# A change to a kernel

A Trainium2 kernel in raw Bass. Each change is traced through the code before it is run; then its result is given, and at the end why.

## The inputs

The reference program's inputs, by name, type and shape:

~~~text
x: float32 [8192, 64]
adj: float32 [8192, 8192]
L0_gnn_W: float32 [2, 128, 64]
L1_gnn_weight: float32 [64, 64]
L1_gnn_bias: float32 [64]
L2_gnn_u: float32 [8192, 64]
L3_gnn_W: float32 [64, 128]
~~~

## The kernel

This version passes the check below. Parts that the changes do not touch are left out, as marked.

~~~python
import concourse.bass as bass
from concourse import mybir
from contextlib import ExitStack
N = 8192
F = 64
P = 128
BLOCK = 512
NB = N // BLOCK
TPB = BLOCK // P
SQUARE = 32
QUARTERS = P // SQUARE
SQUARES = BLOCK // SQUARE
HALF = BLOCK // 2
NT = N // P
SWEEPS = 5
GROUP = 4
NGROUPS = NT // GROUP
X_LOADS = ((0, 0, 4), (1, 4, 8), (3, 8, 16))
SLOT = TPB * BLOCK
SHARED = 5
RING = 8
SLOTS = SHARED + RING
TURN = (14, 15)
FILL_UP = {2: (6, 7, 8, 9, 10, 11, 12, 13), 4: (7, 8, 9, 10, 11, 12, 13)}
FILLS = {2: (1, 1, 3, 1, 1, 1), 4: (3, 1, 2, 1, 0, 0)}
FILL_DOWN = (1, 3, 4, 5, 6, 2, 7, 8, 9)
REUSED_WITHIN = 12
RETAINED = ((NB - 1, NB - 4), (NB - 1, NB - 3), (NB - 1, NB - 2), (NB - 1, NB - 1), (NB - 2, NB - 2))
FILL_LAST = tuple((NB - 1, j) for j in range(NB - 5, NB))
DEGREES_AT = {11: (12, 16), 7: (8, 12), 3: (4, 8), 0: (1, 4)}
DEGREES_LAST = (0, 1)
SHARE = 1.0
TOGETHER = 2
READY_AT = 4
SEVEN_SWEEPS = (2, 3)
SEVENS_OVER = 7
PLAIN_FIRST = 3
SEVENS_BEFORE_PLAIN = 2
PLAIN_END = {(3, NB - 1): 3}
SUMS = 2
COLUMNS = 14
EPS = 1e-5
P_DROP = 0.1
WITH_OWN_OPERAND = (1, 2, 5)
FIRST_CONSTS = 2
LATER_CONSTS = 6
CONSTS_AT = 3
class Row:
    def __init__(self, r):
        self.r = r
        self.sweep = r // NB + 1
        at = r % NB
        upwards = self.sweep in (2, 4, 5)
        self.i = i = NB - 1 - at if upwards else at
        self.half = (self.sweep - 1) % 2
        self.own = self.sweep in WITH_OWN_OPERAND
        self.single = {1: [*range(i + 1, NB), i], 3: [] if i else [i], 5: [*range(i, -1, -1)]}.get(self.sweep, [])
        self.double = {1: [*range(max(0, i - 2), i)], 2: [*range(NB - 1, i, -1)], 3: [*range(i)], 4: [*range(NB - 1, i, -1)]}\
            .get(self.sweep, [])
        self.sevens = []
        if self.sweep in SEVEN_SWEEPS and len(self.double) > SEVENS_OVER:
            first, end = PLAIN_FIRST, len(self.double) - PLAIN_END.get((self.sweep, i), 1)
            between = first + SEVENS_BEFORE_PLAIN
            self.sevens = [j for n, j in enumerate(self.double) if first <= n < end and n != between]
ROWS = [Row(r) for r in range(SWEEPS * NB)]
ROW_OF = {(row.sweep, row.i): row for row in ROWS}
class Block:
    def __init__(self, number, row, j, kind, first, last):
        self.number, self.row, self.j, self.kind, self.first, self.last = number, row, j, kind, first, last
        self.seven = kind == "double" and j in row.sevens
def make_plan():
    plan, count = [], [0]
    def extend(steps):
        for step in steps:
            if callable(step):
                step()
            else:
                plan.append(step)
    def blocks(row, js, kind, at=None):
        for n, j in enumerate(js):
            extend((at or {}).get(n, []))
            whole = {"single": row.single, "double": row.double}.get(kind, js)
            plan.append(("block", Block(count[0], row, j, kind, j == whole[0], j == whole[-1])))
            count[0] += 1
        extend((at or {}).get(len(js), []))
    def late(sweep, i, js, taken=True):
        blocks(ROW_OF[sweep, i], js, "late")
        taking = ("added", plan[-1][1])
        if taken:
            plan.append(taking)
        return taking
    def early(i, js):
        blocks(ROW_OF[1, i], js, "early")
        plan.append(("added_both", plan[-1][1]))
    def row_of(row, post_at, hoisted=False, between=None):
        n_single = 0 if hoisted else len(row.single)
        total = n_single + len(row.double)
        before = [("post", ROWS[row.r - 1])] if row.r % NB or row.sweep == SWEEPS else []
# ... lines 99 to 121 left out
    def upwards(sweep, between=None):
        bottom, before = ROW_OF[sweep, NB - 1], ROW_OF[sweep - 1, NB - 1]
        fill = [*FILL_UP[sweep]]
        fills = FILLS[sweep]
        def fill_with(n, taken=True):
            takings = []
            for _ in range(n):
                i = fill.pop()
                takings.append(late(sweep, i, [i], taken))
            return takings
# ... lines 132 to 168 left out
    def downwards(row):
        if row.sweep == 3 and row.i >= 1 and row.i - 1 not in FILL_UP[4] and row.i - 1 not in TURN:
            late(4, row.i - 1, [row.i - 1])
    for row in ROWS[:NB]:
# ... lines 173 to 215 left out
    for row in ROWS[2 * NB + 3: 3 * NB]:
# ... lines 217 to 221 left out
    def of_sweep_5(i, n):
        done = i + 1 if n >= READY_AT else i + 2
        def some():
            due[0] += 1 / SHARE
            ready = {k: [j for j in js if j >= done and (k, j) not in FILL_LAST] for k, js in open_blocks.items()}
            while due[0] >= TOGETHER and any(ready.values()):
                k = max(ready, key=lambda k: (min(len(ready[k]), TOGETHER), max([0, *ready[k]]), k))
                js = ready.pop(k)[:TOGETHER]
                due[0] -= len(js)
                open_blocks[k] = [j for j in open_blocks[k] if j not in js]
                late(SWEEPS, k, js)
        def own():
            known = [low for at, (low, _) in DEGREES_AT.items() if at > i or at == i and n > 2]
            if known and n in (3, 5, 7) and unturned and unturned[0].i >= max(done, min(known)):
                plan.append(("turn", unturned.pop(0)))
        return [some, own]
    upwards(4, of_sweep_5)
    unposted = [ROWS[4 * NB - 1]]
    for row in ROWS[4 * NB:]:
        row.single = open_blocks[row.i]
        steps = []
        if row.i == NB - 1 or row.i == NB - 2 or row.i % 2:
            steps = [("post", of) for of in unposted]
            unposted = []
        unposted.append(row)
        if len(row.single) == 1:
            blocks(row, row.single, "single")
            plan.append(("first", row))
            plan.extend(steps)
        else:
            blocks(row, row.single, "single", {1: steps})
            plan.append(("first", row))
        if row.i == 15:
            plan.append(("close_upper", row))
        if row.i == 14:
            plan.append(("degree", row))
        if row.i == 13:
            plan.extend(("scale", of) for of in unturned)
        if row.i == 9:
            plan.extend(("turn", of) for of in unturned)
        if row.i == 5:
            plan.extend(("turn_rest", of) for of in unturned)
    for row in unposted:
        plan.append(("post", row))
    return plan
def with_sevens(plan):
    every = [b for what, b in plan if what == "block" and b.seven]
    columns = {(b.row.sweep, b.j) for b in every}
    rows = [row for row in ROWS if row.sevens]
    steps, made = [], 0
    for what, of in plan:
        steps.append((what, of))
        if what == "post" and (of.sweep, of.i) in columns:
            steps.append(("combine", of))
        elif what == "block" and of.seven:
            n = every.index(of)
            of_row = [b for b in every if b.row is of.row]
            if of is of_row[-1]:
                steps.append(("mix", of.row))
            following = every[n + SUMS:n + SUMS + 1]
            if of is not of_row[-1] and following and following[0].row is of.row:
                steps.append(("sums7", following[0]))
        elif of in rows and what == ("post" if of.r % NB == NB - 1 else "doubles"):
            steps.append(("mixed", of))
    return with_first_sums(steps, every)
def with_first_sums(steps, every):
    rows = [row for row in ROWS if row.sevens]
    firsts = {row.r: [b for b in every if b.row is row][:SUMS] for row in rows}
    out = []
    for what, of in steps:
        out.append((what, of))
        if what == "mixed" and of.r + 1 in firsts:
            out.extend(("sums7", b) for b in firsts[of.r + 1])
        elif what == "block" and of.kind == "double" and of.first and of.row in rows and of.row.r - 1 not in firsts:
            out.extend(("sums7", b) for b in firsts[of.row.r])
    return out
def used(row, kind, plan):
    return next(b.number for what, b in plan if what == "block" and b.row is row and b.kind == kind and b.last) + 1
PLAN = with_sevens(make_plan())
BLOCKS = [block for what, block in PLAN if what == "block"]
ADDED = [last for what, last in PLAN if what in ("added", "added_both")]
LOWER_BLOCKS = [b for b in BLOCKS if b.row.sweep == 1 and b.kind != "late" and b.j <= b.row.i]
UPPER_BLOCKS = [b for b in BLOCKS if b.row.sweep == 4 and b.kind == "double"]
DEGREE_BLOCKS = LOWER_BLOCKS + UPPER_BLOCKS
LOWER_OF = {i: [b for b in LOWER_BLOCKS if b.row.i == i] for i in range(NB)}
UPPER_OF = {i: [b for b in UPPER_BLOCKS if b.row.i == i] for i in range(NB)}
PARTS = 2
DEGREE_GROUPS = [*DEGREES_AT.values(), DEGREES_LAST]
def folded_with(rows):
    order = [("lower", b.row.i) for b in LOWER_BLOCKS if b is LOWER_OF[b.row.i][-1]]
    order += [("upper", b.row.i) for b in UPPER_BLOCKS if b is UPPER_OF[b.row.i][-1]]
    return max(n + 1 for n, (_, i) in enumerate(order) if rows[0] <= i < rows[1])
def degree_group(row):
    if row.sweep == SWEEPS:
        return len(DEGREE_GROUPS) - 1
    return [*DEGREES_AT].index(row.i)
class Load:
    def __init__(self, first):
        self.uses, self.slot, self.turn = [first], None, None
def make_loads():
    loads, of, latest = [], [], {}
    for b in BLOCKS:
        at = b.row.i, b.j
        load = latest.get(at)
        near = load and b.number - load.uses[-1].number <= REUSED_WITHIN
        if load and not load.uses[0].seven and (near or b.row.sweep == SWEEPS and at in RETAINED):
            load.uses.append(b)
        else:
            load = latest[at] = Load(b)
            loads.append(load)
        of.append(load)
    return loads, of
def place_loads(loads):
    opened = max(b.number for b in BLOCKS if b.seven)
    free = {slot: -1 if slot >= SHARED else opened for slot in range(SLOTS)}
    turns = {slot: 0 for slot in range(SLOTS)}
    for load in loads:
        first = load.uses[0].number
        slot = min((slot for slot in free if free[slot] < first), key=lambda slot: (free[slot], slot))
        load.slot, load.turn = slot, turns[slot]
        turns[slot] += 1
        free[slot] = load.uses[-1].number
LOADS, LOAD_OF = make_loads()
place_loads(LOADS)
SEVEN_ROWS = [row for row in ROWS if row.sevens]
SEVEN_BLOCKS = [b for b in BLOCKS if b.seven]
COMBINED = [(row.sweep, row.i) for what, row in PLAN if what == "combine"]
def sums_place(sweep, j):
    return sorted({j for s, j in COMBINED if s == sweep}).index(j)
def rows_with_doubles(r):
    return sum(bool(row.double) for row in ROWS[: r + 1])
def rows_with_first(r):
    return sum(bool(row.single or not row.double) for row in ROWS[: r + 1])
def turned_by_tensor(row):
    return row.sweep == 2 and row.i == NB - 1
def closed_by_tensor(row):
    return row.sweep != 4 or row.i > NB - 4
def posts(r):
    return sum(closed_by_tensor(row) for row in ROWS[: r + 1])
def rows_turned_back(r):
    return sum(not closed_by_tensor(row) for row in ROWS[: r + 1])
def rows_with_own(r):
    return sum(turned_by_tensor(row) for row in ROWS[: r + 1])
def rows_in_squares(r):
    return sum(row.own and not turned_by_tensor(row) for row in ROWS[: r + 1])
def added_to(row):
    return max([n + 1 for n, last in enumerate(ADDED) if last.row is row], default=0)
SPARE = [("spare", 0), ("spare", 1)]
SINGLE = [("single_acc", 0), ("single_acc", 1)]
IDLE_FOR = 24
def make_places():
    singles = {bank: [] for bank in SINGLE}
    for n, (what, of) in enumerate(PLAN):
# ... lines 375 to 380 left out
    place_of, before, last, first = {}, {}, {}, None
    for n, (what, of) in enumerate(PLAN):
# ... lines 383 to 406 left out
        before[key] = [last[bank][1]] if bank in last else []
        last[bank] = (n, use)
    return place_of, before
PLACE_OF, USED_BEFORE = make_places()
def make_begun():
    begun, fresh, held_over, count = set(), set(), {}, 0
    for what, of in PLAN:
        if what in ("added", "added_both"):
# ... lines 415 to 426 left out
FRESH, HELD_OVER = make_begun()
def gnn_kernel(nc, adj, x, w_both, w_own, bias, u, identity, ones, out):
    f32 = mybir.dt.float32
    ALU = mybir.AluOpType
    ACT = mybir.ActivationFunctionType
    ctx = ExitStack()
    with ctx:
        def sb(name, shape):
            return ctx.enter_context(nc.sbuf_tensor(name, shape, f32))
        def bank(name):
            return ctx.enter_context(nc.psum_tensor(name, [P, BLOCK], f32))
        def sem(name):
            return ctx.enter_context(nc.semaphore(name))
# ... lines 440 to 443 left out
        sums, both = single_acc
        store = sb("store", [P, SLOTS * SLOT])
        operand = sb("operand", [P, NT, 2 * F])
        partial = sb("partial", [P, NB, BLOCK])
        resid = sb("resid", [P, NT, F])
        w_stack = sb("w_stack", [P, SWEEPS, F])
        bias_sb = sb("bias_sb", [P, F])
        ident = sb("ident", [P, P])
        fold_sb = sb("fold_sb", [P, P])
        lane = sb("lane", [P, SQUARE])
        stack = sb("stack", [P, 2, BLOCK])
        scaled = sb("scaled", [P, 2, TPB, F])
        deg_part = sb("deg_part", [P, 2 * BLOCK])
        deg_quarter = sb("deg_quarter", [P, PARTS, NB, SQUARES])
        deg_plus = sb("deg_plus", [P, NB, TPB])
        rdeg = sb("rdeg", [P, NT])
        keep = sb("keep", [P, TPB, F])
        for_layer = sb("for_layer", [P, 2, TPB, F])
        tanh_out = for_layer
        u_in = for_layer
        centred = sb("centred", [P, GROUP, F])
        by_node = sb("by_node", [P, TPB, F])
        stats = sb("stats", [P, 2, GROUP, 6])
        moments = sb("moments", [P, 2, GROUP, 2])
        sd = sb("sd", [P, 2, GROUP])
        rsd = sb("rsd", [P, GROUP])
        eps = sb("eps", [P, 1])
        banks = {"spare": spare, "single_acc": single_acc}
        def bank_of(key):
            name, n = PLACE_OF[key]
            return banks[name][n]
        mixing = scaled[:, :, :, :].rearrange("p s t f -> p (s t f)")
        def inside(at, *dims):
            base = store[:, at:at + 1]
            return bass.AP(base.tensor, base.offset, [base.ap[0], *([step, count] for step, count in dims), [1, HALF]])
        def sums_at(b):
            return SEVEN_BLOCKS.index(b) % SUMS * 3 * BLOCK
        def block_sums(b):
            at = sums_at(b)
            return inside(at, (BLOCK, 2)), inside(at + HALF, (BLOCK, 2)), inside(at + 2 * BLOCK, (HALF, 2))
        def operand_sums(sweep, j):
            at = SUMS * 3 * BLOCK + sums_place(sweep, j) * 4 * 2 * F
            return [store[:, at + n * 2 * F:at + (n + 1) * 2 * F].rearrange("p (t f) -> p t f", t=2) for n in range(4)]
        def below(i):
            return store[:, i * BLOCK:(i + 1) * BLOCK]
        loaded = [sem(f"loaded{i}") for i in range(SLOTS)]
        x_loaded = [sem(f"x_loaded{i}") for i in range(len(X_LOADS))]
        first_consts = sem("first_consts")
        later_consts = sem("later_consts")
# ... lines 493 to 495 left out
        blocks_used = sem("blocks_used")
# ... lines 497 to 507 left out
        step = sem("step")
# ... lines 509 to 527 left out
        mix_done = sem("mix_done")
        sevens_taken = sem("sevens_taken")
        weights_cleared = sem("weights_cleared")
        def data_of(b):
            at = LOAD_OF[b.number].slot * SLOT
            return store[:, at:at + SLOT]
        def wait_loaded(wait_ge, b):
            load = LOAD_OF[b.number]
            wait_ge(loaded[load.slot], 16 * (load.turn + 1))
        def wait_saved(wait_ge, r):
            first = rows_with_doubles(min(r, NB - 1))
            if r < NB and first:
                wait_ge(partial_added, first)
            if r >= NB and rows_with_doubles(r) > first:
                wait_ge(partial_saved, rows_with_doubles(r) - first)
        def wait_partial(wait_ge, row):
            if row.sweep == 1:
                return
            before = ROW_OF[row.sweep - 1, row.i]
            if before.double:
                wait_saved(wait_ge, before.r)
            if before.sevens:
                wait_ge(sevens_taken, SEVEN_ROWS.index(before) + 1)
        def wait_operand(wait_ge, sweep, j):
            if sweep == 1:
                wait_ge(first_ready, j * TPB // GROUP + 1)
            elif sweep == 2:
                wait_ge(tanh_ready, ROW_OF[1, j].r + 1)
            else:
                wait_ge(norm_ready, ROW_OF[sweep - 1, j].r + 1 - NB)
        def tiles(i):
            return slice(i * TPB, (i + 1) * TPB)
        def half_of(half):
            return slice(half * F, (half + 1) * F)
        def nodes_of(half):
            return slice(half * HALF, (half + 1) * HALF)
        block = ctx.enter_context(nc.Block())
        @block.sync
        def _(sp):
            last_in = {}
            for n, load in enumerate(LOADS):
                b = load.uses[0]
                for piece, (at, first, end) in enumerate(X_LOADS):
                    if at == n:
                        cut = slice(first * GROUP, end * GROUP)
                        sp.dma_start(resid[:, cut, :], x[:, cut, :]).then_inc(x_loaded[piece], 16)
                old = last_in.get(load.slot)
                if old:
                    sp.wait_ge(blocks_used, old.uses[-1].number + 1)
                    for use in old.uses:
                        if use in DEGREE_BLOCKS:
                            sp.wait_ge(deg_added, DEGREE_BLOCKS.index(use) + 1)
                elif load.slot < SHARED:
                    sp.wait_ge(blocks_used, SEVEN_BLOCKS[-1].number + 1)
                last_in[load.slot] = load
                sp.dma_start(store[:, load.slot * SLOT:(load.slot + 1) * SLOT], adj[b.row.i, b.j])\
                    .then_inc(loaded[load.slot], 16)
        @block.gpsimd
        def _(pool):
            pool.memset(w_stack[:, 2:4, :], 0.0).then_inc(weights_cleared, 1)
            pool.memset(deg_quarter[:, 1:], 0.0).then_inc(deg_cleared, 1)
            for row in ROWS:
                if row.sweep == 3:
                    pool.wait_ge(norm_ready, row.r - 1 - NB)
                    pool.dma_start(u_in[:, row.r % 2], u[:, tiles(row.i), :]).then_inc(u_loaded[row.r % 2], 16)
        @block.tensor
        def _(pe):
            waited = {}
            def wait_new(semaphore, value):
                if waited.get(semaphore.name, 0) < value:
                    waited[semaphore.name] = value
                    pe.wait_ge(semaphore, value)
            def tiles_of(b):
                return data_of(b).rearrange("p (t i) -> p t i", t=TPB)
            def one_product(b, acc):
                stream = tiles_of(b)
                for t in range(TPB):
                    for h in range(2):
                        last = nc.tensor.matmul(
                            acc[half_of(h), 0:HALF], operand[:, b.j * TPB + t, half_of(b.row.half)],
                            stream[:, t, nodes_of(h)], start=b.first and t == 0, stop=b.last and t == TPB - 1)
                return last
            def single(b):
                if b.first:
                    wait_place(("single", b.row.r))
                return one_product(b, single_acc[b.row.r % 2])
            def wait_place(key):
                for what, of in USED_BEFORE[key]:
                    if what == "added":
                        wait_new(added_taken, ADDED.index(of) + 1)
                    elif what == "turn":
                        wait_new(own_ready, rows_with_own(of.r))
                    elif what == "single":
                        wait_new(first_taken, rows_with_first(of.r))
                    elif what == "seven":
                        wait_new(sevens_taken, SEVEN_ROWS.index(of) + 1)
                    else:
                        wait_new(deg_taken, degree_group(of) + 1)
            def two_products(b, acc):
                stream = tiles_of(b)
                for t in range(TPB):
                    for half in range(2):
                        last = nc.tensor.matmul(
                            acc[half_of(half), :], operand[:, b.j * TPB + t, half_of(half)], stream[:, t, :],
                            start=b.first and t == 0, stop=b.last and t == TPB - 1)
                return last
# ... lines 634 to 657 left out
            def double(b):
                if b.seven:
                    return seven_products(b)
                if b.first and rows_with_doubles(b.row.r - 2):
                    wait_new(sums_ready, rows_with_doubles(b.row.r - 2))
                    wait_saved(wait_new, b.row.r - 2)
                return two_products(b, double_acc[b.row.r % 2])
            group_bank = [None]
            def early_or_late(b):
                if b.first:
                    wait_place(b.number)
                    group_bank[0] = bank_of(b.number)
                return (two_products if b.kind == "early" else one_product)(b, group_bank[0])
            def turn(row):
                wait_new(later_consts, 16 * LATER_CONSTS)
                wait_operand(wait_new, row.sweep, row.i)
                wait_place(("turn", row.r))
                acc = bank_of(("turn", row.r))
                for k in range(2):
                    for h in range(2):
                        t = 2 * h + k
                        last = nc.tensor.matmul(acc[half_of(h), k * P:(k + 1) * P], operand[:, row.i * TPB + t, half_of(row.half)], ident[:, :], start=True, stop=True)
                last.then_inc(turned, 1)
# ... lines 681 to 714 left out
            def degrees(row):
                first, end = DEGREE_GROUPS[degree_group(row)]
                wait_new(fold_made, 1)
                wait_new(deg_cleared, 1)
                wait_new(deg_squared, folded_with((first, end)))
                wait_place(("degree", row.r))
                acc = bank_of(("degree", row.r))
                for part in range(PARTS):
                    last = nc.tensor.matmul(acc[:, 0:(end - first) * SQUARES], fold_sb[:, :],
                                            deg_quarter[:, part, first:end].rearrange("p i b -> p (i b)"), start=part == 0, stop=part == PARTS - 1)
                last.then_inc(deg_summed, 1)
            for what, of in PLAN:
                if what == "block":
                    wait_operand(wait_new, of.row.sweep, of.j)
                    if of.kind in ("double", "early"):
                        wait_operand(wait_new, of.row.sweep + 1, of.j)
                    wait_loaded(wait_new, of)
                    multiply = {"single": single, "double": double, "early": early_or_late, "late": early_or_late}
                    multiply[of.kind](of).then_inc(blocks_used, 1)
                elif what == "turn" and turned_by_tensor(of):
                    turn(of)
                elif what == "post" and closed_by_tensor(of):
                    post(of)
                elif what == "degree":
                    degrees(of)
        @block.scalar
        def _(act):
            deviations = [0]
            def deviation(n, slot):
                deviations[0] += 1
                act.wait_ge(var_ready, deviations[0])
                nc.scalar.activation(sd[:, slot, 0:n], moments[:, slot, 0:n, 1], ACT.Sqrt, bias=eps[:, 0:1]).then_inc(sd_ready, 1)
            def scale_own(row):
                wait_operand(act.wait_ge, row.sweep, row.i)
                act.wait_ge(deg_taken, 1 + next(n for n, (first, end) in enumerate(DEGREE_GROUPS) if first <= row.i < end))
                if row.r >= (SWEEPS - 1) * NB + 2:
                    act.wait_ge(squares_ready, rows_in_squares(row.r - 2))
                for t in range(TPB):
                    last = nc.scalar.activation(scaled[:, row.r % 2, t], operand[:, row.i * TPB + t, half_of(row.half)],
                                                ACT.Copy, scale=deg_plus[:, row.i, t:t + 1])
                last.then_inc(own_scaled, 1)
            act.wait_ge(eps_set, 1)
            for g in range(2):
                deviation(GROUP, g % 2)
            act.wait_ge(weights_cleared, 1)
            upper, lower = half_of(0), half_of(1)
            act.dma_start(w_stack[upper, 0, :], w_both[upper, 0, :]).then_inc(first_consts, 16)
            act.dma_start(w_stack[lower, 0, :], w_own[upper, 0, :]).then_inc(first_consts, 16)
            def load_constants():
                act.dma_start(w_stack[upper, 2:SWEEPS:2, :], w_both[upper, 2:SWEEPS:2, :]).then_inc(later_consts, 16)
                act.dma_start(w_stack[upper, 1, :], w_own[lower, 0, :]).then_inc(later_consts, 16)
                act.dma_start(w_stack[lower, 1:4:2, :], w_both[lower, 1:4:2, :]).then_inc(later_consts, 16)
                act.dma_start(w_stack[lower, 4, :], w_own[lower, 1, :]).then_inc(later_consts, 16)
                for to, of in ((bias_sb, bias), (ident, identity)):
                    act.dma_start(to[:], of[:]).then_inc(later_consts, 16)
            for g in range(2, NGROUPS):
                deviation(GROUP, g % 2)
            for what, row in PLAN:
                if what in ("block", "added", "added_both", "combine", "sums7", "mixed", "close_upper", "degree"):
                    continue
                slot = row.r % 2
                if what == "mix":
                    n = SEVEN_ROWS.index(row)
                    act.wait_ge(blocks_used, max(b.number for b in SEVEN_BLOCKS if b.row is row) + 1)
                    if n:
                        act.wait_ge(mix_done, n)
                    nc.scalar.copy(mixing[half_of(row.half), :], both[half_of(1 - row.half), :]).then_inc(first_product_saved, 1)
                elif what == "doubles" and row.sweep > 1:
                    act.wait_ge(blocks_used, used(row, "double", PLAN))
                    other = half_of(1 - row.half)
                    nc.scalar.copy(partial[other, row.i, :], double_acc[slot][other, :]).then_inc(partial_saved, 1)
                elif what == "scale" or what == "turn" and row.sweep == SWEEPS and row is not ROWS[-1]:
                    scale_own(row)
                elif what == "turn" and turned_by_tensor(row):
# ... lines 789 to 793 left out
                elif what == "post":
# ... lines 795 to 801 left out
                    if row.sweep in (2, 3, 4):
                        deviation(TPB, 0)
                    if row.sweep == SWEEPS:
                        if row is ROWS[-1]:
                            act.wait_ge(half_done, 1)
                            first = slice(row.i * TPB, row.i * TPB + TPB // 2)
# ... lines 808 to 814 left out
            for slot in range(2):
                act.wait_ge(out_stored[slot], 16 * (NB // 2 + slot))
        @block.vector
        def _(dve):
            steps = [0]
            def link(instruction):
                steps[0] += 1
                instruction.then_inc(step, 1)
                dve.wait_ge(step, steps[0])
            norms = [0]
            def variances(values, n, slot):
                for t in range(n):
                    last = nc.vector.bn_stats(stats[:, slot, t, :], values[:, t, :])
                link(last)
                for t in range(n):
                    last = nc.vector.bn_aggr(moments[:, slot, t, :], stats[:, slot, t, :])
                last.then_inc(var_ready, 1)
            def normalize(values, n, slot):
                norms[0] += 1
                dve.wait_ge(sd_ready, norms[0])
                link(nc.vector.reciprocal(rsd[:, 0:n], sd[:, slot, 0:n]))
                for t in range(n):
                    last = nc.vector.tensor_scalar(centred[:, t, :], values[:, t, :], moments[:, slot, t, 0:1],
                                                   rsd[:, t:t + 1], ALU.subtract, ALU.mult)
                link(last)
            def first_variances(g):
                dve.wait_ge(x_loaded[next(n for n, (_, _, end) in enumerate(X_LOADS) if g < end)], 16)
                variances(resid[:, g * GROUP:(g + 1) * GROUP, :], GROUP, g % 2)
            def first_operand(g):
                if g + 1 < NGROUPS:
                    first_variances(g + 1)
                cut = slice(g * GROUP, (g + 1) * GROUP)
                normalize(resid[:, cut, :], GROUP, g % 2)
                nc.vector.tensor_scalar_max(operand[:, cut, 0:F], centred[:, :, :], 0.0).then_inc(first_ready, 1)
            def make_folding():
                dve.wait_ge(later_consts, 16 * LATER_CONSTS)
                link(nc.vector.reduce_sum(lane[:, :], ident[:, :].rearrange("p (q r) -> p r q", q=QUARTERS),
                                          axis=mybir.AxisListType.X))
                nc.vector.tensor_copy(fold_sb[:, :].rearrange("p (q r) -> p q r", q=QUARTERS),
                                      lane[:, :].unsqueeze(1).to_broadcast([P, QUARTERS, SQUARE])).then_inc(fold_made, 1)
            folds = [0]
            def fold(part, i, sums):
                folds[0] += 1
                nc.vector.transpose(deg_part[:, BLOCK:], sums).then_inc(deg_turned, 1)
                dve.wait_ge(deg_turned, folds[0])
                if folds[0] == 1:
                    dve.wait_ge(deg_cleared, 1)
                nc.vector.reduce_sum(deg_quarter[:, part, i, :], deg_part[:, BLOCK:].rearrange("p (b c) -> p b c", c=SQUARE),
                                     axis=mybir.AxisListType.X).then_inc(deg_squared, 1)
                dve.wait_ge(deg_squared, folds[0])
            def add_lower(n, b):
                data, mine = data_of(b), LOWER_OF[b.row.i]
                wait_loaded(dve.wait_ge, b)
                nc.vector.tensor_tensor(deg_part[:, :], data[:, 0:2 * BLOCK], data[:, 2 * BLOCK:], ALU.add).then_inc(deg_added, 1)
                dve.wait_ge(deg_added, n + 1)
                to = below(b.row.i)
                if b is mine[0]:
                    link(nc.vector.tensor_tensor(to, deg_part[:, 0:BLOCK], deg_part[:, BLOCK:], ALU.add))
                else:
                    link(nc.vector.tensor_tensor(to, to, deg_part[:, 0:BLOCK], ALU.add))
                    link(nc.vector.tensor_tensor(to, to, deg_part[:, BLOCK:], ALU.add))
                if b is mine[-1]:
                    fold(0, b.row.i, to)
            def add_upper(n, b):
                acc, data, mine = deg_part[:, :], data_of(b), UPPER_OF[b.row.i]
                wait_loaded(dve.wait_ge, b)
                if b is mine[0]:
                    nc.vector.tensor_tensor(acc, data[:, 0:2 * BLOCK], data[:, 2 * BLOCK:], ALU.add).then_inc(deg_added, 1)
                else:
                    link(nc.vector.tensor_tensor(acc, acc, data[:, 0:2 * BLOCK], ALU.add))
                    nc.vector.tensor_tensor(acc, acc, data[:, 2 * BLOCK:], ALU.add).then_inc(deg_added, 1)
                dve.wait_ge(deg_added, n + 1)
                if b is mine[-1] and b.row.i:
                    close_upper(b.row.i)
            def close_upper(i):
                link(nc.vector.tensor_tensor(deg_part[:, 0:BLOCK], deg_part[:, 0:BLOCK], deg_part[:, BLOCK:], ALU.add))
                fold(1, i, deg_part[:, 0:BLOCK])
            def add_to(to, got, fresh):
                if fresh:
                    return nc.vector.tensor_copy(to, got)
                return nc.vector.tensor_tensor(to, got, to, ALU.add)
            def turn_in_squares(row, features=range(F // SQUARE)):
                if row.sweep == SWEEPS:
                    dve.wait_ge(own_scaled, row.r + 1 - (SWEEPS - 1) * NB)
                    before = ROW_OF[SWEEPS - 1, row.i]
                    dve.wait_ge(*((sums_ready, rows_with_doubles(before.r)) if before.double else (first_taken, rows_with_first(before.r))))
                    own, stacked = scaled[:, row.r % 2], partial[:, row.i, :]
                else:
                    if row.r >= 2:
# ... lines 904 to 914 left out
            def wait_stack(row):
                if closed_by_tensor(ROWS[row.r - 2]):
                    dve.wait_ge(posted, posts(row.r - 2))
                else:
                    dve.wait_ge(turned_back, rows_turned_back(row.r - 2))
            def turn_back(row):
                dve.wait_ge(sums_ready, rows_with_doubles(row.r))
                for c in range(F // SQUARE):
                    at = row.half * F + c * SQUARE
                    sums = stack[at:at + SQUARE, row.r % 2, :].rearrange("p (t n) -> p t n", t=TPB)
                    for q in range(QUARTERS):
                        part = slice(q * SQUARE, (q + 1) * SQUARE)
                        last = nc.vector.transpose(by_node[part, :, c * SQUARE:(c + 1) * SQUARE], sums[:, :, part])
                last.then_inc(turned_back, 1)
                dve.wait_ge(turned_back, rows_turned_back(row.r))
            def take_first(row):
                if row.double and not row.single:
                    return
                if 2 <= row.r < (SWEEPS - 1) * NB:
                    wait_stack(row)
                part = half_of(row.half)
                stacked = partial[part, row.i, :] if row.sweep == SWEEPS else stack[part, row.r % 2, :]
                if row.single:
                    dve.wait_ge(blocks_used, used(row, "single", PLAN))
# ... lines 939 to 953 left out
                last.then_inc(first_taken, 1)
            def combine(row):
                sweep, j = row.sweep, row.i
                if sweep != SEVEN_SWEEPS[0]:
# ... lines 958 to 982 left out
            def mix(row):
# ... lines 984 to 987 left out
                if added_to(row):
                    dve.wait_ge(added_taken, added_to(row))
                dve.wait_ge(blocks_used, max(b.number for b in SEVEN_BLOCKS if b.row is row) + 1)
                stacked = stack[mine, row.r % 2, :]
                nc.vector.tensor_tensor(stacked, sums[mine, :], partial[mine, row.i, :], ALU.add)
# ... lines 993 to 996 left out
                by_halves = stacked.rearrange("p (h i) -> p h i", h=2)
                nc.vector.tensor_tensor(by_halves, by_halves, common.unsqueeze(1).to_broadcast([F, 2, HALF]), ALU.add).then_inc(mix_done, 1)
            def mixed(row):
                n = SEVEN_ROWS.index(row)
                mine, other = half_of(row.half), half_of(1 - row.half)
                wait_saved(dve.wait_ge, row.r)
                dve.wait_ge(mix_done, n + 1)
                part = partial[other, row.i, :]
                by_halves = part.rearrange("p (h i) -> p h i", h=2)
                second = part[:, nodes_of(1)]
                link(nc.vector.tensor_tensor(part, sums[other, :], part, ALU.add))
                link(nc.vector.tensor_tensor(by_halves, both[other, nodes_of(0)].unsqueeze(1).to_broadcast([F, 2, HALF]), by_halves, ALU.add))
                link(nc.vector.tensor_tensor(second, both[mine, nodes_of(0)], second, ALU.add))
                nc.vector.tensor_tensor(second, sums[mine, nodes_of(1)], second, ALU.add).then_inc(sevens_taken, 1)
            def take_doubles(row):
                part, other = half_of(row.half), half_of(1 - row.half)
# ... lines 1013 to 1017 left out
                else:
# ... lines 1019 to 1024 left out
                    if row.sevens:
                        dve.wait_ge(mix_done, SEVEN_ROWS.index(row) + 1)
                        before = stack[part, row.r % 2, :]
                last = nc.vector.tensor_tensor(stack[part, row.r % 2, :], got[part, :], before, ALU.add)
# ... lines 1029 to 1032 left out
            def take_added(last, count):
                row = last.row
                dve.wait_ge(blocks_used, last.number + 1)
                wait_partial(dve.wait_ge, row)
                if count:
                    dve.wait_ge(added_taken, count)
                got = bank_of(("taken", last.number))
                for h in range(2):
                    adding = add_to(partial[half_of(row.half), row.i, nodes_of(h)], got[half_of(h), 0:HALF],
                                    ("added", count, row.sweep) in FRESH)
                adding.then_inc(added_taken, 1)
            def take_both(last, count):
                dve.wait_ge(blocks_used, last.number + 1)
                if count:
                    dve.wait_ge(added_taken, count)
                got = bank_of(("taken", last.number))
                add_to(partial[:, last.row.i, :], got[:, :], ("added", count, 1) in FRESH).then_inc(added_taken, 1)
            def take_degrees(row):
                n = degree_group(row)
                first, end = DEGREE_GROUPS[n]
                dve.wait_ge(deg_summed, n + 1)
                got = bank_of(("degree", row.r))[:, 0:(end - first) * SQUARES]\
                    .rearrange("p (i t q) -> p i t q", i=end - first, q=QUARTERS)
                for q in range(QUARTERS):
                    part = slice(q * SQUARE, (q + 1) * SQUARE)
                    last = nc.vector.tensor_scalar_add(deg_plus[part, first:end], got[part, :, :, q], 1.0)
                last.then_inc(deg_taken, 1)
                dve.wait_ge(deg_taken, n + 1)
                link(nc.vector.reciprocal(rdeg[:, first * TPB:end * TPB], deg_plus[:, first:end, :].rearrange("p i t -> p (i t)")))
            def finish(row):
                slot, k = row.r % 2, row.r % NB
                got = natural[slot][:, 0:TPB * F].rearrange("p (t f) -> p t f", t=TPB)
                value = resid[:, tiles(row.i), :]
                if row.sweep == 2:
                    dve.wait_ge(tanh_ready, row.r + 1)
                    link(nc.vector.tensor_tensor(value, value, tanh_out[:, slot], ALU.add))
                if row.sweep == 3:
                    dve.wait_ge(u_loaded[slot], 16 * (k // 2 + 1))
                    dve.wait_ge(later_consts, 16 * LATER_CONSTS)
                    nc.vector.tensor_scalar(keep[:, :, :], u_in[:, slot], P_DROP, 1.0 / (1.0 - P_DROP),
                                            ALU.is_ge, ALU.mult)
                    with_bias = bias_sb[:, :].unsqueeze(1).to_broadcast([P, TPB, F])
                    link(nc.vector.tensor_tensor(value, value, with_bias, ALU.add))
                if not closed_by_tensor(row):
                    turn_back(row)
                    got = by_node[:, :, :]
                if row.sweep in (3, 4):
                    if closed_by_tensor(row):
                        dve.wait_ge(posted, posts(row.r))
                    nc.vector.tensor_tensor(value, got, value, ALU.add).then_inc(natural_taken, 1)
                    dve.wait_ge(natural_taken, row.r + 1 - 2 * NB)
                if row.sweep in (2, 4):
                    variances(value, TPB, 0)
                    normalize(value, TPB, 0)
                    nc.vector.tensor_scalar_max(operand[:, tiles(row.i), 0:F], centred[:, 0:TPB, :], 0.0)\
                        .then_inc(norm_ready, 1)
                if row.sweep == 3:
                    variances(value, TPB, 0)
                    normalize(value, TPB, 0)
                    nc.vector.scalar_tensor_tensor(operand[:, tiles(row.i), F:2 * F], centred[:, 0:TPB, :], 0.0,
                                                   keep[:, :, :], ALU.max, ALU.mult).then_inc(norm_ready, 1)
                if row.sweep == SWEEPS:
                    if row is ROWS[-1]:
                        dve.wait_ge(half_posted, 1)
                    else:
                        dve.wait_ge(posted, posts(row.r))
                    for t in range(TPB):
                        if row is ROWS[-1] and t == TPB // 2:
                            last.then_inc(half_done, 1)
                            dve.wait_ge(posted, posts(row.r))
                            got = double_acc[0][:, 0:TPB * F].rearrange("p (t f) -> p t f", t=TPB)
                        at = row.i * TPB + t
                        last = nc.vector.scalar_tensor_tensor(value[:, t, :], got[:, t, :], rdeg[:, at:at + 1],
                                                              value[:, t, :], ALU.mult, ALU.add)
                    last.then_inc(natural_taken, 1)
# ... lines 1108 to 1112 left out
            for what, of in PLAN:
                if what == "block":
                    if of in LOWER_BLOCKS:
                        add_lower(DEGREE_BLOCKS.index(of), of)
                    elif of in UPPER_BLOCKS:
                        add_upper(DEGREE_BLOCKS.index(of), of)
                elif what == "turn" and not turned_by_tensor(of):
                    turn_in_squares(of, range(F // SQUARE - 1) if of is ROWS[-1] else range(F // SQUARE))
                elif what == "turn_rest":
                    turn_in_squares(of, range(F // SQUARE - 1, F // SQUARE))
                elif what == "first":
                    take_first(of)
                    if of.r == 2 * NB:
                        make_folding()
                elif what == "combine":
                    combine(of)
                elif what == "sums7":
                    make_sums(of)
                elif what == "mix":
                    mix(of)
                elif what == "mixed":
                    mixed(of)
                elif what == "doubles":
                    take_doubles(of)
                elif what == "added":
                    take_added(of, count)
                    count += 1
                elif what == "added_both":
                    take_both(of, count)
                    count += 1
                elif what == "post" and of.sweep > 1:
                    finish(of)
                elif what == "close_upper":
                    close_upper(0)
                elif what == "degree":
                    take_degrees(of)
def kernel(x, adj, L0_gnn_W, L1_gnn_weight, L1_gnn_bias, L2_gnn_u, L3_gnn_W):
    import numpy as np
    from concourse import bacc
    from concourse.bass_utils import run_bass_kernel_spmd
    def by_partition(a):
        return np.ascontiguousarray(np.asarray(a).reshape(NT, P, F).transpose(1, 0, 2))
    w0, w1 = np.asarray(L0_gnn_W)
    w3 = np.asarray(L3_gnn_W).T
    eye = np.eye(F, dtype=np.float32)
    both = [w0[:F], w1[:F], np.asarray(L1_gnn_weight), eye, w3[F:]]
    arrays = {
        "adj": np.ascontiguousarray(
            np.asarray(adj).reshape(NB, BLOCK, NB, TPB, P).transpose(0, 2, 4, 3, 1)
        ).reshape(NB, NB, P, TPB * BLOCK),
        "x": by_partition(x),
        "w_both": np.ascontiguousarray(np.stack([np.concatenate([w, w]) for w in both], axis=1)),
        "w_own": np.ascontiguousarray(np.stack([np.concatenate([w0[F:], w1[F:]]), np.concatenate([w3[:F], w3[:F]])], axis=1)),
        "bias": np.ascontiguousarray(np.broadcast_to(np.asarray(L1_gnn_bias), (P, F))),
        "u": by_partition(L2_gnn_u),
        "identity": np.eye(P, dtype=np.float32),
        "ones": np.ones((P, 1), np.float32),
    }
    nc = bacc.Bacc("TRN2", target_bir_lowering=False, num_devices=1)
    aps = {name: nc.dram_tensor("in_" + name, a.shape, mybir.dt.float32, kind="ExternalInput").ap()
           for name, a in arrays.items()}
    aps["out"] = nc.dram_tensor("out_rows", (P, NT, F), mybir.dt.float32, kind="ExternalOutput").ap()
    gnn_kernel(nc, **aps)
    got = run_bass_kernel_spmd(nc, [{"in_" + name: a for name, a in arrays.items()}], core_ids=[0])
    rows = got.results[0]["out_rows"]
    return np.ascontiguousarray(np.asarray(rows).transpose(1, 0, 2)).reshape(N, F)
~~~

## The check

Each version is built for the chip and then run in the instruction-level simulator with its race detector on. The run must end, and the outputs must be finite and agree with the reference within bounds. A version can fail by a data race, a semaphore race, a deadlock, NaN or inf, wrong values, a read of memory that it has not written, or a refusal by the build. The simulator fills memory that was never written with NaN and refuses most reads of bytes that still belong to an earlier tile.

## Change 1, to the kernel above

~~~diff
--- before.py
+++ after.py
@@ -25,18 +25,18 @@
 FILLS = {2: (1, 1, 3, 1, 1, 1), 4: (3, 1, 2, 1, 0, 0)}
 FILL_DOWN = (1, 3, 4, 5, 6, 2, 7, 8, 9)
 REUSED_WITHIN = 12
-RETAINED = ((NB - 1, NB - 4), (NB - 1, NB - 3), (NB - 1, NB - 2), (NB - 1, NB - 1), (NB - 2, NB - 2))
+RETAINED = ()
 FILL_LAST = tuple((NB - 1, j) for j in range(NB - 5, NB))
-DEGREES_AT = {11: (12, 16), 7: (8, 12), 3: (4, 8), 0: (1, 4)}
-DEGREES_LAST = (0, 1)
+DEGREES_AT = {11: (0, NB)}
 SHARE = 1.0
 TOGETHER = 2
 READY_AT = 4
-SEVEN_SWEEPS = (2, 3)
+UPPER_SWEEP = 2
+SEVEN_SWEEPS = (3, 4)
 SEVENS_OVER = 7
 PLAIN_FIRST = 3
 SEVENS_BEFORE_PLAIN = 2
-PLAIN_END = {(3, NB - 1): 3}
+PLAIN_END = {}
 SUMS = 2
 COLUMNS = 14
 EPS = 1e-5
@@ -251,10 +251,6 @@
         else:
             blocks(row, row.single, "single", {1: steps})
             plan.append(("first", row))
-        if row.i == 15:
-            plan.append(("close_upper", row))
-        if row.i == 14:
-            plan.append(("degree", row))
         if row.i == 13:
             plan.extend(("scale", of) for of in unturned)
         if row.i == 9:
@@ -301,19 +297,17 @@
 BLOCKS = [block for what, block in PLAN if what == "block"]
 ADDED = [last for what, last in PLAN if what in ("added", "added_both")]
 LOWER_BLOCKS = [b for b in BLOCKS if b.row.sweep == 1 and b.kind != "late" and b.j <= b.row.i]
-UPPER_BLOCKS = [b for b in BLOCKS if b.row.sweep == 4 and b.kind == "double"]
+UPPER_BLOCKS = [b for b in BLOCKS if b.row.sweep == UPPER_SWEEP and b.kind == "double"]
 DEGREE_BLOCKS = LOWER_BLOCKS + UPPER_BLOCKS
 LOWER_OF = {i: [b for b in LOWER_BLOCKS if b.row.i == i] for i in range(NB)}
 UPPER_OF = {i: [b for b in UPPER_BLOCKS if b.row.i == i] for i in range(NB)}
 PARTS = 2
-DEGREE_GROUPS = [*DEGREES_AT.values(), DEGREES_LAST]
+DEGREE_GROUPS = [*DEGREES_AT.values()]
 def folded_with(rows):
     order = [("lower", b.row.i) for b in LOWER_BLOCKS if b is LOWER_OF[b.row.i][-1]]
     order += [("upper", b.row.i) for b in UPPER_BLOCKS if b is UPPER_OF[b.row.i][-1]]
     return max(n + 1 for n, (_, i) in enumerate(order) if rows[0] <= i < rows[1])
 def degree_group(row):
-    if row.sweep == SWEEPS:
-        return len(DEGREE_GROUPS) - 1
     return [*DEGREES_AT].index(row.i)
 class Load:
     def __init__(self, first):
@@ -472,7 +466,7 @@
         def bank_of(key):
             name, n = PLACE_OF[key]
             return banks[name][n]
-        mixing = scaled[:, :, :, :].rearrange("p s t f -> p (s t f)")
+        mixing = store[:, SHARED * SLOT - BLOCK:SHARED * SLOT]
         def inside(at, *dims):
             base = store[:, at:at + 1]
             return bass.AP(base.tensor, base.offset, [base.ap[0], *([step, count] for step, count in dims), [1, HALF]])
@@ -770,7 +764,7 @@
             for g in range(2, NGROUPS):
                 deviation(GROUP, g % 2)
             for what, row in PLAN:
-                if what in ("block", "added", "added_both", "combine", "sums7", "mixed", "close_upper", "degree"):
+                if what in ("block", "added", "added_both", "combine", "sums7", "mixed", "degree"):
                     continue
                 slot = row.r % 2
                 if what == "mix":
@@ -884,7 +878,7 @@
                     link(nc.vector.tensor_tensor(acc, acc, data[:, 0:2 * BLOCK], ALU.add))
                     nc.vector.tensor_tensor(acc, acc, data[:, 2 * BLOCK:], ALU.add).then_inc(deg_added, 1)
                 dve.wait_ge(deg_added, n + 1)
-                if b is mine[-1] and b.row.i:
+                if b is mine[-1]:
                     close_upper(b.row.i)
             def close_upper(i):
                 link(nc.vector.tensor_tensor(deg_part[:, 0:BLOCK], deg_part[:, 0:BLOCK], deg_part[:, BLOCK:], ALU.add))
@@ -1142,8 +1136,6 @@
                     count += 1
                 elif what == "post" and of.sweep > 1:
                     finish(of)
-                elif what == "close_upper":
-                    close_upper(0)
                 elif what == "degree":
                     take_degrees(of)
 def kernel(x, adj, L0_gnn_W, L1_gnn_weight, L1_gnn_bias, L2_gnn_u, L3_gnn_W):
~~~

### Trace

1. The diff, hunk by hunk.
 - Constants: `RETAINED` and `PLAIN_END` are emptied. `DEGREES_AT` becomes one group (0, 16) at i = 11. `UPPER_SWEEP = 2`, and the seven-product sweeps move from (2, 3) to (3, 4).
 - Plan of sweep 5: the `close_upper` and `degree` steps go.
 - `UPPER_BLOCKS` is taken from sweep 2. `DEGREE_GROUPS` has one entry. `degree_group` loses its sweep 5 case.
 - `mixing` moves from `scaled` (2*4*64 = 512 columns) to `store[:, 9728:10240]`.
 - ACT skip list: `close_upper` is dropped.
 - `add_upper` closes every row, row 0 included. The DVE branch for `close_upper` goes.

2. Do the degree sums still cover everything? Sweep 2 has `double` = range(15, i, -1), so `UPPER_OF[i]` holds every j > i, as sweep 4 did. Row 15 has no upper blocks, and its part 1 comes from `pool.memset(deg_quarter[:, 1:], 0.0)`. Row 0 has 15 blocks and is now closed at its last one. No `close_upper` step is planned any more, so removing the branch leaves nothing unhandled.

3. Is `deg_part` shared between lower and upper sums? The lower blocks are non-late ones of sweep 1 with `b.j <= b.row.i`, and the upper ones belong to sweep 2. A row's lower sum is moved into `below(i)` after each block, linked. No printed line uses `deg_part` for the seven products. `combine`, `make_sums` and part of `mix` are left out, but they now act in sweeps 3 and 4, after the last upper sum.

4. The two matmuls of the single degree group write `acc[:, 0:256]`: 1 KiB per partition, inside one 2 KiB bank. `take_degrees` reads 16*4*4 = 256 columns. `scale_own` waits `deg_taken` for 1 + 0 = 1. `own` lets turns of sweep 5 start only for i < 11, or at i = 11 with n > 2. The plan line that places the degree step in `upwards` is left out. `folded_with((0, 16))` asks for 16 lower folds and 15 upper ones, 31 in all, and all of them occur by the end of sweep 2.

5. Which columns have operand sums? In sweep 3, row 15 has 15 doubles, n runs over 3..13 without 5, so j = 3, 4, 6..13: ten columns. In sweep 4, row 0 gives j = 15 - n = 12, 11, 9..2: ten columns. `operand_sums` starts at 2*3*512 = 3072 and takes 512 each, so it ends at 3072 + 5120 = 8192. `mixing` at 9728..10239 overlaps none of it. The sums of the blocks end at 3072. `below(15)` ends at 8192. Within the seven-product phase the new place is free.

6. Why `scaled` could no longer serve: turns of sweep 5 fill `scaled` through `scale_own` during sweep 4, where mixing now also happens. The move avoids that overlap. Successive mixes are ordered by `act.wait_ge(mix_done, n)` before the next copy.

7. Does anyone else own columns 9728..10239? SLOT = 4*512 = 2048, so slot 4 is columns 8192..10239, and `mixing` is its last quarter. Slots 0 to 4 become load slots after the last seven block: `place_loads` gives them `free = opened`, where `opened` is that block's number. Call it S. It is row (4, 0), n = 13, j = 2.

8. What guards the first load into slot 4? For a shared slot with no `old`, sync issues `sp.wait_ge(blocks_used, SEVEN_BLOCKS[-1].number + 1)`, which is S + 1, then the DMA. That value says PE has finished the last seven product. It says nothing of ACT or DVE work that starts at that same count.

9. What happens at the same value elsewhere? For "mix" of row (4, 0), ACT waits `blocks_used` for max seven number + 1, again S + 1, then for `mix_done` n, then runs `nc.scalar.copy(mixing[half_of(row.half), :], both[...])`. So the write of `mixing` begins only after S + 1, exactly when slot 4 opens. DVE waits `blocks_used` too and forms its result up to `mix_done`. Lines of `mix` are left out, yet the ACT write alone is enough.

10. Is slot 4 really loaded? After S there remain block (0, 1) of sweep 4 and the open blocks of sweep 5. Column 0 is never ready during sweep 4, since `done` is at least 1, so 16 blocks of column 0 remain, and four more from `FILL_LAST` ((15, 11) to (15, 14)) and (15, 15). `place_loads` picks the least `(free, slot)`. Ring slots with last use below S go first, at most eight of them. Then the ties at `free == S` go to slots 0, 1, 2, 3, 4, ahead of any ring slot. Reused ring slots have `free` above S and lose. Slot 4 is therefore taken by about the 13th load at the latest, out of more than 20. With `RETAINED` empty nothing diverts these loads.

11. Might an earlier load on the sync queue hold back the slot 4 DMA until the mix is over? Those ring loads wait for `blocks_used` of old uses below S, and slots 0 to 3 wait S + 1. `deg_added` concerns sweeps 1 and 2 only. Sync has no wait on `mix_done`, `first_product_saved` or `sevens_taken`. So the DMA into slot 4 can be issued as soon as S completes, while ACT copies. Both write columns 9728..10239 in partitions of `half_of(1)`, and no semaphore orders them. In the passing code `mixing` lay in `scaled`, which no load touches, so S + 1 was a sufficient wait.

12. Which accesses could still be saved by PE order? PE blocks of row 64 onward may wait on `sevens_taken`, but a prefetch does not wait for its own consuming block. Prefetching is the ring's purpose, so this closes nothing.

13. Remaining places. Slot supply: sweep 4 now runs on 8 ring slots, but no retained load holds any, against 13 less 5 before; `min` over free slots has the same room. Late groups beside the seven rows rest on `make_places`, which is left out. `take_added` of sweep 5 waits `sevens_taken` of (4, k). The order of post and doubles that decides it is in `row_of`, left out. Neither gives a printed fault.

14. Forecast: the certain finding is the unordered pair in slot 4, DMA load against the ACT copy (and the finish of the mix) for row (4, 0). It exists on every schedule, since both start from `blocks_used` = S + 1. Wrong values could follow on it, but the race detector would meet the overlap first. A deadlock from hidden placement is only possible.

Verdict before the run: it fails with a data race (chance of passing: 5 in 100).

### Result

The version failed with a data race.

~~~text
RaceCondition: Single-core race (core 0)
WRITE(store) without proper synchronization with prior op READ(store) which is DVE instruction #3155, but this WRITE is only synchronized with DVE instructions through #3148. The current op is SDMA packets on HWDGE queue of SP (qSPDynamicHW) engines 0,1,2,3,4,5,6,7,8,9,10,11,12,13,14,15 (#783 on engine 0).
Prior Instruction I-17752 : DVE TensorTensor wait:S[step]>=923 out=[dt.float32@store_set+1713664:[[26624, 64], [1, 256]]] in=[dt.float32@store_set+1713664:[[26624, 64], [1, 256]], dt.float32@store_set+1713920:[[26624, 64], [1, 256]]] op=AluOpType.add  update:S[step]++1
Current Instruction I-1864 :  SP DMACopy wait:S[blocks_used]>=774 out=[dt.float32@store_set+8192:[[26624, 128], [1, 2048]]] in=[dt.float32@in_adj_set+50331648:[[2048, 128], [1, 2048]]] queue=qSPDynamicHW mode=Copy oob_is_err=True cce_op=AluOpType.bypass single_packet=False ant_dge_precooked=True  update:S[loaded4]+=16
~~~

## Trying a fix

Step 11 found this fault. The wait for 774 is its S + 1, and `loaded4` names slot 4. The prior operation is the DVE half of `mix`: 1713664 = 64*26624 + 9728, so it reads `mixing` in partitions 64 to 127, which no wait of sync covers.

~~~diff
--- before.py
+++ after.py
@@ -574,4 +574,6 @@
                 elif load.slot < SHARED:
                     sp.wait_ge(blocks_used, SEVEN_BLOCKS[-1].number + 1)
+                    if load.slot == SHARED - 1:
+                        sp.wait_ge(mix_done, len(SEVEN_ROWS))
                 last_in[load.slot] = load
                 sp.dma_start(store[:, load.slot * SLOT:(load.slot + 1) * SLOT], adj[b.row.i, b.j])\
~~~

The last `mix_done` follows the ACT copy and the DVE reads of `mixing`, so the first load of slot 4 comes after both; later loads of that slot follow it. The mix needs only blocks up to S, whose loads stand earlier on the sync queue, so the wait should close no cycle. Likely the run then reaches sweep 5. The risk is a second fault there, in left-out lines or in the placement around row (4, 0). Chance of passing: 77 in 100.

The patched version passed the check.

The run confirms that waiting for the last `mix_done` before slot 4 opens removes the reported race, and no second fault showed; the patched version was not run on a chip. The patch cures the fault. It gives up the overlap of the first slot 4 load, and of loads behind it on sync, with the last mix. That the reported DVE operation belongs to `mix` is read from its address, and that `mix_done` "follows the ACT copy and the DVE reads of `mixing`" rests partly on left-out lines of `mix`.

## Why change 1 failed

The deciding rule is that engines run independently, as the Trainium skill's "Trainium Architecture — The Big Picture" states: a count raised by PE orders a DMA after PE's work, not after ACT or DVE work that starts at that same count. Before the change `mixing` lay in `scaled`, which no load writes, so PE's count was enough.

On a chip nothing orders the two either, so a late mix could read adjacency data and an early load could be overwritten. How often that happens is not run.

The trace in hindsight. Steps 7 to 11 decided it, and they hold: `mixing` is the last quarter of slot 4, and its load and the mix share one threshold.

The message names the DVE read rather than the ACT copy that step 9 stressed; step 14 held both. The result settles that slot 4 is loaded, by block (12, 0). Step 9 relied on partly left-out `mix`, and step 13 left `make_places` and `row_of` open; the patched version shows no fault there. The deadlock of step 14 was only called possible, and the patched version does not have it.

To carry over. When a scratch buffer is moved into memory that later becomes a DMA slot, check that the wait which opens the slot covers the last reader and writer of the scratch, not only the engine whose count opened it before.
